# A change to a kernel

A Trainium2 kernel in raw Bass. Each change is traced through the code before it is run; then its result is given, and at the end why.

## The inputs

The reference program's inputs, by name, type and shape:

~~~text
x: float32 [4, 512, 256]
ctx_1024: float32 [4, 512, 256]
L0_ffn_kernel: bfloat16 [256, 256]
L0_ffn_input_scale: float32 [1]
L0_ffn_kernel_scale: float32 [1]
L0_ffn_bias: bfloat16 [256]
L1_xattn_Wq: float32 [256, 256]
L1_xattn_Wkv: float32 [512, 256]
L1_xattn_Wproj: float32 [256, 256]
L1_xattn_bproj: float32 [256]
L1_ffn_router_weight: float32 [8, 256]
L1_ffn_router_bias: float32 [8]
L1_ffn_gate_up_proj: float32 [8, 1024, 256]
L1_ffn_gate_up_proj_bias: float32 [8, 1024]
L1_ffn_down_proj: float32 [8, 256, 512]
L1_ffn_down_proj_bias: float32 [8, 256]
~~~

## The kernel

This version passes the check below. Parts that the changes do not touch are left out, as marked.

~~~python
from contextlib import ExitStack
import concourse.bass as bass
import math
import numpy as np
from concourse import mybir
F32, F16, BF16, I32 = mybir.dt.float32, mybir.dt.float16, mybir.dt.bfloat16, mybir.dt.int32
ALU, ACT, AX = mybir.AluOpType, mybir.ActivationFunctionType, mybir.AxisListType
P = 128
B, S, D = 4, 512, 256
H, HD = 16, 16
T = S // P
KD = D // P
NT = B * T
E, I = 8, 512
# ... lines 15 to 18 left out
QUADS = H // 4
# ... lines 20 to 24 left out
WS = 16.0
LIMIT, EPS = 7.0, 1e-5
# ... lines 27 to 38 left out
HI = B * S // P
# ... lines 40 to 43 left out
def need(eng, sem, value):
    if not (isinstance(value, int) and value <= 0):
        eng.wait_ge(sem, value)
def tables():
    pos = np.arange(S, dtype=np.float64)
    base = (np.arange(0, HD, 2) + 0.4 * HD) / (1.4 * HD)
    scale = base[None, :] ** (pos / 512.0)[:, None]
# ... lines 51 to 84 left out
    out["before"] = np.tile((np.arange(E)[None, :] < np.arange(E)[:, None]).astype(np.float32)[None], (P, 1, 1))
    out["route_consts"] = np.concatenate([out.pop(name).reshape(P, -1) for name, _ in ROUTE_CONSTS], axis=1)
    return out
def route_parts(consts, table=ROUTE_CONSTS):
    parts, at = {}, 0
# ... lines 90 to 95 left out
def list_parts(raw, raw_next):
# ... lines 97 to 99 left out
    at = [n_no // 2]
# ... lines 101 to 129 left out
def xattn_ffn_moe_kernel(nc, t, out):
# ... lines 131 to 136 left out
    with ExitStack() as both:
# ... lines 138 to 140 left out
        bias16, logit, ident16 = keep("bias16", [P, E, 8]), keep("logit", [P, NT, E]), keep("ident16", [P, P], F16)
# ... lines 142 to 147 left out
        with ExitStack() as early:
            prep = early_buffers(lambda name, shape, dt=F32: early.enter_context(nc.sbuf_tensor(name, shape, dt)))
# ... lines 150 to 168 left out
def load_expert(sp, t, raw, w_in, e):
    gu = t["gate_up_t"].rearrange("e (k p) j -> e p k j", k=KD)[e]
    sp.dma_start(raw[:, 0:GU].rearrange("p (k j) -> p k j", k=KD), gu).then_inc(w_in, 16)
    dn = t["down_t"].rearrange("e (k p) d -> e p k d", k=IT)[e]
    sp.dma_start(raw[:, GU:].rearrange("p (k d) -> p k d", k=IT), dn).then_inc(w_in, 16)
def phase_a(nc, t, out, stack0_d, stack1_d, max_d, x_d, xr_d, raw, raw_next, w, bias16, routing, ident16, prep):
    with ExitStack() as ctx:
# ... lines 176 to 187 left out
        lists = list_parts(raw, raw_next)
# ... lines 189 to 191 left out
        half_power = sb("half_power", [P, T])
        wp = sb("wp", [P, QUADS, D])
# ... lines 194 to 198 left out
        wr = [sb(f"wr{i}", [P, KD, E], F16) for i in range(2)]
        bn6, mv = ([prep[f"{n}_0"]] + [sb(f"{n}_{j}", [P, T, w_]) for j in range(1, 4)] for n, w_ in (("bn6", 6), ("mv", 2)))
        ve, rstd, neg_mean, shift = ([sb(f"{n}_{j}", [P, T]) for j in range(4)] for n in ("ve", "rstd", "neg_mean", "shift"))
        v1 = [sb(f"v1_{i}", [P, T, H, HD + 1]) for i in range(2)]
        sq1 = sb("sq1", [P, 2, HP, S], F16)
        kz1 = sb("kz1", [P, 2, HP, S], F16)
        neg_max = sb("neg_max", [P, T, 2, 2])
        max16 = sb("max16", [P, T, 2, 2, 2], F16)
        max_t = sb("max_t", [8, S], F16)
        p32 = sb("p32", [P, RING, 4, S])
        o_raw, o_t = sb("o_raw", [P, 2, S]), sb("o_t", [P, QUADS, S])
# ... lines 210 to 216 stand in the diff
        pv = ctx.enter_context(nc.psum_tensor("pv", [P, 2, 512], F32))
        w8a = x_a[:].rearrange("p t d -> p (t d)")[:, 0:KD * D]
        w8b = x_a[:].rearrange("p t d -> p (t d)")[:, KD * D:2 * KD * D]
        qa, qb = x_n[:].rearrange("p t d -> p (t d)"), x3[:].rearrange("p k n -> p (k n)")
        OUT_LN = 3
# ... lines 222 to 231 left out
        ln_bn, ln_mv, ln_ve, ln_rs, ln_out = ([sem(f"ln{j}_{n}") for j in range(4)] for n in ("bn", "mv", "ve", "rs", "out"))
# ... lines 233 to 241 left out
        r_out, r_take, r_back, r_add = (sem(f"r_{n}") for n in ("out", "take", "back", "add"))
# ... lines 243 to 249 left out
        st1_in = [sem(f"st1_in{i}") for i in range(QUADS)]
# ... lines 251 to 254 left out
        m_in = [sem(f"m_in{i}") for i in range(QUADS)]
# ... lines 256 to 260 left out
        den_mm, den_rec, den_spread, den_turn = (sem(f"den_{n}") for n in ("mm", "rec", "spread", "turn"))
        o_norm = sem("o_norm")
        x_bias = sem("x_bias")
        pr_mm, pr_x = sem("pr_mm"), sem("pr_x")
        row_hi, row_lo = sem("row_hi"), sem("row_lo")
        tr4, t4_ok = sem("tr4"), sem("t4_ok")
# ... lines 267 to 270 left out
        list_in, list_pre, list_step, list_low, list_mm, list_took = (sem(f"list_{n}") for n in ("in", "pre", "step", "low", "mm", "took"))
# ... lines 272 to 274 left out
        LAST = B - 1
        SLOTS = 2 * H
        halves, quads, chunks = range(2), range(QUADS), [(half, c) for half in range(2) for c in range(T)]
        twos = [(half, cc) for half in range(2) for cc in range(2)]
        tiles = [(q, pair, qt) for q in quads for pair in range(2) for qt in range(T)]
# ... lines 280 to 286 stand in the diff
        ARGS |= {name: quads for name in ("den", "den_rec", "den_spread", "den_turn", "max_copy", "max_split",
                                        "max_store", "max_turn", "o_norm", "o_take", "stack1")}
        ARGS |= {name: range(E) for name in ("w_load", "list_low", "list_rows")}
        ARGS |= {name: range(3) for name in ("normalise", "quantise", "root", "stats")}
        ARGS |= {name: twos for name in ("r_add", "r_back", "r_outs", "r_take")}
        ARGS |= {name: range(SLOTS) for name in ("exp", "score")}
        ARGS |= {name: pieces for name in ("w_high", "w_low")}
        ARGS |= {name: chunks for name in ("r_mask", "r_scores")}
        ARGS |= {name: tiles for name in ("max_reduce", "maxima")}
        ARGS |= {name: range(SLOTS // 2) for name in ("values",)}
        def all_steps():
            placed = [(place, (name, b, arg)) for name, batches in ORDER.items() for b, places in enumerate(batches)
                      for place, arg in zip(places, ARGS.get(name, (0,)))]
# ... lines 300 to 313 stand in the diff
        def banks_free(planned):
            order, done = [], set()
            filled = {"misc": [None, None], "sc": [None, None]}
            def emit(step):
# ... lines 318 to 324 stand in the diff
                            for reader in READ_IN[was[0]]:
                                emit((reader, was[1], was[2]))
                    filled[pair] += [step] * n
                done.add(step)
                order.append(step)
            for step in planned:
                emit(step)
            return order
# ... lines 333 to 339 stand in the diff
                if name in steps:
                    steps[name](b, arg)
        block = ctx.enter_context(nc.Block())
        @block.sync
        def _(sp):
# ... lines 345 to 353 left out
            def load_ctx_t(b):
                sp.dma_start(ctx_t[:], t["ctx_t"].rearrange("(k p) (b n) -> b p k n", k=KD, b=B)[b]).then_inc(ctx_t_in, 16)
# ... lines 356 to 362 left out
            for dst, name in ((wkv, "wkv_t"), (wq, "wq_t")):
                sp.dma_start(dst[:], t[name].rearrange("(k p) d -> p k d", k=KD)).then_inc(w_raw_in, 16)
# ... lines 365 to 406 left out
            def stack1(b, q):
                sp.wait_ge(st1_out[q // 2], (b + 1) * 4 * 16)
                need(sp, s_mm, b * 64 - 48 + q * 16)
                for w in range(2):
                    for par in range(2):
                        dst = (sq1 if w == 0 else kz1)[par * ROW:par * ROW + KR, q // 2, q % 2 * 2:q % 2 * 2 + 2]
                        sp.dma_start(dst, heads_of(stack1_d, w, q, QUADS, par)).then_inc(st1_in[q], 16)
            def max_store(b, q):
                sp.wait_ge(m_cp, b * QUADS + q + 1)
                need(sp, m_in[q], b * 32)
                sp.dma_start(max_d[q], max_t[:]).then_inc(m_out, 16)
                sp.wait_ge(m_out, (b * QUADS + q + 1) * 16)
# ... lines 419 to 433 left out
            def next_x(b, _):
                sp.wait_ge(ffn_x, (b + 1) * 2)
                sp.dma_start(x_d.rearrange("(b t) p d -> b p t d", b=B)[b], x_p[b % 2][:]).then_inc(x_mid, 16)
                if b + 2 < B:
                    sp.wait_ge(ln_out[2], b + 1)
                    sp.wait_ge(x_mid, (b + 1) * 16)
                    load_x(b + 2)
            def x_back_(b, _):
# ... lines 442 to 445 left out
                sp.dma_start(x_a[:], x_d.rearrange("(b t) p d -> b p t d", b=B)[b]).then_inc(x_back, 16)
# ... lines 447 to 453 stand in the diff
                if e == 0:
# ... lines 455 to 465 left out
            def list_load(b, _):
                sp.wait_ge(w_lo, EARLY_E * WP)
                sp.dma_start(lists["numbers"], t["list_no"]).then_inc(list_in, 16)
            run({"list_load": list_load, "share_store": share_store, "turn0_store": turn0_store, "stack0": stack0, "qk_store": qk_store, "stack1": stack1, "max_store": max_store,
                 "next_ctx": next_ctx, "next_ctx_t": next_ctx_t, "next_x": next_x, "x_back": x_back_, "out_store": out_store, "w_load": w_load})
            sp.wait_ge(share_out, LAST * 16)
            sp.wait_ge(x_out, B * 2 * 16)
        @block.gpsimd
        def _(pool):
            pool.memset(half_power[:], -0.5).then_inc(half_ok, 1)
# ... lines 476 to 480 left out
            def root(b, j):
                pool.wait_ge(ln_ve[j], 2 * b + 2)
                pool.tensor_tensor(rstd[j][:], ve[j][:], half_power[:], ALU.pow).then_inc(ln_rs[j], 1)
                pool.wait_ge(ln_rs[j], 2 * b + 1)
                pool.tensor_tensor(shift[j][:], neg_mean[j][:], rstd[j][:], ALU.mult).then_inc(ln_rs[j], 1)
# ... lines 486 to 499 left out
            def den_spread_(b, q):
                n = b * QUADS + q
                pool.wait_ge(den_rec, n + 1)
# ... lines 503 to 510 stand in the diff
            def centre(x, dst, b, j):
                act.wait_ge(ln_rs[j], 2 * b + 2)
                for i in range(T):
                    ins = act.activation(dst[:, i, :], x[:, i, :], ACT.Identity, bias=shift[j][:, i:i + 1],
                                         scale=rstd[j][:, i:i + 1])
                ins.then_inc(ln_out[j], 1)
            def normalise(b, j):
                if j == 0:
                    need(act, rot_q, b * 2 - 1)
                    centre(x_p[b % 2], x_r, b, j)
                if j == 2:
# ... lines 522 to 535 stand in the diff
                    need(act, st0_out[0], b * 4 * 16)
                    need(act, st0_out[1], b * 4 * 16)
                    need(act, r_out, b * 4)
                act.wait_ge(tr0, b * 4 + TURN0.index(arg) + 1)
                act.activation(t0[w][0][:, half, :], bank("turn0", arg), ACT.Copy).then_inc(t0_hi, 1)
            def state_low(b, half):
# ... lines 542 to 545 left out
                act.activation(state_s[0][:, half, :, :, 0:HD], heads(state), ACT.Copy).then_inc(state_hi, 1)
            def r_take_(b, arg):
# ... lines 548 to 551 left out
                act.activation(o_r[:, n % 2, :], bank("r_outs", arg), ACT.Copy).then_inc(r_take, 1)
            def linear_scale(b, u):
# ... lines 554 to 556 left out
                act.activation(y_a[:].rearrange("p t d -> p (t d)"), bank("linear", u), ACT.Copy,
                               scale=s_both[:, 0:1]).then_inc(ffn_y, 1)
            def turn3_take(b, k):
                act.wait_ge(tr3, b * 2 + k + 1)
                need(act, qk_mm, b * 4)
                act.activation(x3[:, k, :], bank("turn3", k), ACT.Copy).then_inc(t3_ok, 1)
            def qk_high(b, n):
                act.wait_ge(qk_mm, b * 4 + n + 1)
                need(act, st1_out[n % 2], (b * 4 + 2 * (n // 2)) * 16)
                act.activation(t1[0][:, n % 2, :], bank("qk", n), ACT.Copy).then_inc(qk_hi, 1)
            def v_take(b, u):
                act.wait_ge(v_mm, b * 2 + u + 1)
                need(act, pv_mm, (b - 1) * SLOTS // 2)
                act.activation(v1[b % 2][:, 2 * u:2 * u + 2, :, 0:HD],
                               bank("v", u).rearrange("p (t h d) -> p t h d", t=2, h=H),
                               ACT.Copy).then_inc(v_ok, 1)
            def exp(b, slot):
                n = b * SLOTS + slot
                for i in range(2):
# ... lines 576 to 578 left out
                    act.activation(p32[:, n // 2 % RING, 2 * (n % 2) + i, :], st[:, i, :], ACT.Exp, scale=QSCALE).then_inc(s_exp, 1)
            def o_take_(b, q):
# ... lines 581 to 590 stand in the diff
                    act.wait_ge(w_in[e % 2], (e // 2 + 1) * 2 * 16)
                cols = slice(i * WSTEP, (i + 1) * WSTEP)
                act.activation(w[0][:, e, cols], (raw, raw_next)[e % 2][:, cols], ACT.Copy, scale=WS).then_inc(w_hi, 1)
# ... lines 594 to 596 left out
            run({"route_exp": route_exp, "normalise": normalise, "normalise_a": normalise_a, "turn0_high": turn0_high, "state_low": state_low, "r_take": r_take_,
# ... lines 598 to 600 left out
        def _(dve):
# ... lines 602 to 619 left out
            def quantise_weights(b, _):
                dve.wait_ge(masks_in, 3 * 16)
                dve.tensor_copy(ident16[:], ident[:]).then_inc(const_ok, 1)
# ... lines 623 to 635 left out
            def variance(x, b, j):
                need(dve, ln_out[j], b)
                need(dve, ln_rs[j], 2 * b)
                for i in range(T):
                    ins = dve.bn_stats(bn6[j][:, i, :], x[:, i, :])
                ins.then_inc(ln_bn[j], 1)
                dve.wait_ge(ln_bn[j], b + 1)
                for i in range(T):
                    ins = dve.bn_aggr(mv[j][:, i, :], bn6[j][:, i, :])
                ins.then_inc(ln_mv[j], 1)
                dve.wait_ge(ln_mv[j], b + 1)
                dve.tensor_scalar(ve[j][:], mv[j][:, :, 1], EPS, None, ALU.add).then_inc(ln_ve[j], 1)
                dve.tensor_scalar(neg_mean[j][:], mv[j][:, :, 0], -1.0, None, ALU.mult).then_inc(ln_ve[j], 1)
# ... lines 649 to 656 left out
            def normalise(b, j):
                if j == 1:
                    dve.wait_ge(ln_rs[j], 2 * b + 1)
# ... lines 660 to 663 left out
                    ins.then_inc(ln_out[j], 1)
            def rotate(b, _):
# ... lines 666 to 669 left out
                two = lambda a: a[:].rearrange("p t (i two) -> p (t i) two", two=2)
# ... lines 671 to 693 left out
            def state_low(b, half):
                dve.wait_ge(state_hi, b * 2 + half + 1)
                dve.tensor_tensor(state_s[1][:, half, :, :, 0:HD], heads(state), state_s[0][:, half, :, :, 0:HD],
                                  ALU.subtract).then_inc(state_lo, 1)
# ... lines 698 to 704 left out
                    dve.tensor_tensor(rm[:, m % RM], bank("r_scores", arg, g).rearrange("p (h n) -> p h n", h=4),
                                      causal[:, None, :].to_broadcast([P, 4, P]), ALU.mult).then_inc(r_mask, 1)
            def r_add_(b, arg):
                half, cc = arg
                dve.wait_ge(r_back, b * 4 + half * 2 + cc + 1)
                xs = x_p[b % 2][:, 2 * cc:2 * cc + 2, half * P:(half + 1) * P].rearrange("p t (h d) -> p t h d", d=HD)
                back = bank("r_back", arg).rearrange("p (t h d) -> p t h d", t=2, d=2 * HD)[:, :, :, 0:HD]
                dve.tensor_tensor(xs, back, xs, ALU.add).then_inc(r_add, 1)
            def quantise(b, i):
# ... lines 714 to 719 left out
                if i == 0:
                    dve.wait_ge(ln_out[1], b + 1)
# ... lines 722 to 734 left out
            def copy_q(b, k):
                dve.wait_ge(xq_tr, b * 2 + k + 1)
                need(dve, ffn_mm, b * 2)
                dve.tensor_copy(xq_t[:, k, :], bank("turn_q", k)[:, 0:256].bitcast(BF16)).then_inc(xq_cp, 1)
            def linear_add(b, u):
# ... lines 740 to 745 left out
                xs = x_p[b % 2][:, 2 * u:2 * u + 2, :]
                dve.tensor_tensor(xs, xs, y_b[:], ALU.add).then_inc(ffn_x, 1)
            def qk_low(b, n):
                dve.wait_ge(qk_hi, b * 4 + n + 1)
                dve.tensor_tensor(t1[1][:, n % 2, :], bank("qk", n), t1[0][:, n % 2, :],
                                  ALU.subtract).then_inc(qk_lo, 1)
            def max_reduce(b, arg):
# ... lines 753 to 756 left out
                dve.tensor_reduce(neg_max[:, qt, :, pair], sc[:], AX.X, ALU.max, negate=True).then_inc(m_max, 1)
            def max_split(b, q):
# ... lines 759 to 763 left out
                dve.tensor_tensor(max16[:, :, :, 1, :], neg_max[:], max16[:, :, :, 0, :],
                                  ALU.subtract).then_inc(m_16, 1)
            def max_copy(b, q):
                n = b * QUADS + q
                dve.wait_ge(m_tr, n + 1)
                need(dve, m_out, n * 16)
                dve.tensor_copy(max_t[:], bank("max_turn", q)[0:8, 0:256].bitcast(F16)).then_inc(m_cp, 1)
            def den_rec_(b, q):
# ... lines 772 to 782 stand in the diff
            def o_add(b, u):
                dve.wait_ge(x_bias, b + 1)
# ... lines 785 to 796 stand in the diff
                                         1 / WS, bias_r[:, None, :].to_broadcast([P, T, E]), ALU.mult, ALU.add).then_inc(rt_ok, 1)
            def w_low(_, arg):
                e, i = arg
                dve.wait_ge(w_hi, e * WP + i + 1)
                cols = slice(i * WSTEP, (i + 1) * WSTEP)
                dve.scalar_tensor_tensor(w[1][:, e, cols], (raw, raw_next)[e % 2][:, cols], WS, w[0][:, e, cols],
                                         ALU.mult, ALU.subtract).then_inc(w_lo, 1)
            def counted(sem_, at):
# ... lines 805 to 827 left out
            def list_low_(b, e):
                need(dve, list_mm, e - LOW_HOT + 1)
                dve.tensor_tensor(lists["low_hot"][:, e % LOW_HOT], lists["low_no"],
                                  lists["low16"][:, e, None, :].to_broadcast([P, P, FIRST]), ALU.is_equal).then_inc(list_low, 1)
            def list_take(b, _):
                dve.wait_ge(list_mm, E)
                dve.tensor_copy(lists["rows_first"], sc[:, 1, 256:256 + E * HI]).then_inc(list_took, 1)
# ... lines 835 to 840 left out
                choose_experts(dve, done, logit[:, tiles_, :], route_const["before"], tmp, chosen[:, :, tiles_])
# ... lines 842 to 857 left out
        def _(pe):
# ... lines 859 to 864 left out
            def take(name, arg, read_by, i=0):
                last = read[bank_no[name, arg][0]]
                if last[0] is not None:
                    pe.wait_ge(*last[0])
                last[:] = [last[1], read_by]
                return bank(name, arg, i)
# ... lines 871 to 896 left out
            def r_scores(b, arg):
# ... lines 898 to 900 left out
                tok = slice(c * P, (c + 1) * P)
# ... lines 902 to 912 left out
            def r_outs(b, arg):
# ... lines 914 to 917 left out
                for c in range(2 * cc, 2 * cc + 2):
                    tok = slice(c * P, (c + 1) * P)
# ... lines 920 to 946 left out
            def linear(b, u):
                to = take("linear", u, (ffn_y, b * 2 + u + 1))
                pe.wait_ge(xq_cp, (b + 1) * 2)
                for i in range(2):
                    tok = slice((2 * u + i) * P, (2 * u + i + 1) * P)
# ... lines 952 to 955 left out
            def turn3(b, k):
# ... lines 957 to 959 left out
                pe.wait_ge(ln_out[2], b + 1)
# ... lines 961 to 972 left out
            def v(b, u):
# ... lines 974 to 977 left out
                for i in range(2):
                    tok = slice((2 * u + i) * P, (2 * u + i + 1) * P)
# ... lines 980 to 983 left out
            def maxima(b, arg):
# ... lines 985 to 994 left out
            def max_turn(b, q):
# ... lines 996 to 1004 left out
            def score(b, slot):
# ... lines 1006 to 1019 left out
            def values(b, n):
# ... lines 1021 to 1027 left out
                for i in range(4):
                    rows = slice(i * 32, i * 32 + HD + 1)
                    ins = pe.matmul(pv[rows, q % 2, :], v1[b % 2][:, kt, 4 * q + i, :],
# ... lines 1031 to 1069 stand in the diff
                to = take("route", 0, (rt_ok, b + 1))
                pe.wait_ge(t4_ok, (b + 1) * 2)
# ... lines 1072 to 1078 stand in the diff
                pe.wait_ge(m_cp, B * QUADS)
                pe.wait_ge(list_in, 16)
                pe.wait_ge(choose_step, LAST * CHOOSE_STEPS)
                pre = sc[:, 1, 0:E * (FIRST + 1)].rearrange("p (e t) -> p e t", e=E)
                pe.matmul(pre, lists["lower"], chosen[:, :, 0:FIRST + 1], start=True, stop=False, skip_group_check=True)
# ... lines 1084 to 1087 left out
            def list_rows(b, e):
                pe.wait_ge(list_low, e + 1)
                for i in range(FIRST):
                    ins = pe.matmul(sc[:, 1, 256 + e * HI:256 + (e + 1) * HI], lists["low_hot"][:, e % LOW_HOT, :, i],
                                    lists["high_token"][:, :, e * FIRST + i], start=(i == 0), stop=(i == FIRST - 1))
                ins.then_inc(list_mm, 1)
            run({"list_pre": list_pre_, "list_rows": list_rows, "quantise_weights": quantise_weights,
# ... lines 1095 to 1101 stand in the diff
W8_STEPS = 10
QUANT_STEPS = 7
CHOOSE_STEPS, WEIGH_STEPS = 7, 5
def phase_m(nc, t, out, xr_d, w, raw, raw_next, bias16, routing, ident16):
    with ExitStack() as ctx:
# ... lines 1107 to 1110 left out
        SPARE = E * HI
        GX = 4
        GROUPS = ((0, 1), (1, 2), (2, 4), (4, E))
        LAST = slice((B - 1) * T, B * T)
        logit, chosen, combine, consts, tmp, base = routing
        const = route_parts(consts)
        lists = list_parts(raw, raw_next)
# ... lines 1118 to 1158 left out
        def _(sp):
# ... lines 1160 to 1162 left out
            sp.dma_start(xr_d.rearrange("(t p) c -> p t c", p=P)[:, LAST, D:], combine[:, LAST, :]).then_inc(share_out, 16)
# ... lines 1164 to 1170 left out
        def _(act):
            def take_x(i):
                act.wait_ge(x_tr, i + 1)
                need(act, up_mm, 2 * (i - 1))
                act.activation(xt[:, i % 2].rearrange("p k h n -> p (k h n)"), tr_ps[:, i % 2, :].bitcast(F16),
                               ACT.Copy).then_inc(xt_ok, 1)
            def unit(n):
# ... lines 1178 to 1181 left out
                for q in range(2):
                    cols, it = slice(q * ROWS, (q + 1) * ROWS), 2 * half + q
                    ins = act.activation(glu[:, half, cols], gu_ps[:, 2 * half, cols], ACT.Gelu_apprx_sigmoid,
                                         bias=bias_now[:, i % 2, it:it + 1], scale=1 / WS)
                ins.then_inc(glu_ok, 1)
                act.wait_ge(up_mm, n + 1)
                for q in range(2):
                    cols, it = slice(q * ROWS, (q + 1) * ROWS), 2 * half + q
                    ins = act.activation(up[:, half, cols], gu_ps[:, 2 * half + 1, cols], ACT.Identity,
                                         bias=bias_now[:, i % 2, 4 + it:5 + it])
# ... lines 1192 to 1256 left out
        def _(dve):
# ... lines 1258 to 1283 left out
            def take_rows(g):
                first, last = GROUPS[g]
                at = slice(first * HI, last * HI)
# ... lines 1287 to 1311 left out
            def look_up(k, i, hi):
# ... lines 1313 to 1320 left out
            def list_rows(i):
                at = slice(0, 2) if i == 0 else bass.ds(look_up(0, i, SPARE + 2 * E - 2), 2)
# ... lines 1323 to 1353 left out
            def collect(i):
                at = slice(0, 1) if i == 0 else bass.ds(look_up(1, i, E - 1), 1)
# ... lines 1356 to 1395 left out
        def _(pe):
            WX = ((0, 0), (0, 1), (1, 0))
            regs = {}
            def look_up(i):
# ... lines 1400 to 1406 left out
            def weights(i, hl, cols):
                at = slice(0, 1) if i == 0 else bass.ds(regs[i], 1)
                return w[hl][:, at, cols].rearrange("p o c -> p (o c)")
            def turn_x(i):
# ... lines 1411 to 1434 left out
            def down(i):
# ... lines 1436 to 1438 left out
                for it in range(IT):
                    if it % 2 == 0:
                        pe.wait_ge(h_lo, 2 * i + it // 2 + 1)
                    for j, (wi, hi) in enumerate(WX):
                        for r in range(2):
                            ins = pe.matmul(dn_ps[:, i % 2, r * D:(r + 1) * D],
# ... lines 1445 to 1447 left out
                                            skip_group_check=True)
# ... lines 1449 to 1493 left out
LATE_FROM = 3
# ... lines 1495 to 1510 stand in the diff
     "next_ctx": ((76,), (200,), (462,)),
     "stack1": ((138, 147, 159, 165), (363, 381, 428, 487), (707, 713, 719, 801), (967, 979, 1005, 1054)),
     "next_ctx_t": ((39,), (153,), (507,)),
# ... lines 1514 to 1526 stand in the diff
     "qk_high": ((33, 38, 126, 135), (141, 160, 333, 352), (367, 388, 655, 673), (709, 723, 947, 960)),
     "r_take": ((50, 57, 71, 77), (167, 178, 192, 201), (411, 425, 445, 467), (726, 743, 777, 792)),
     "v_take": ((18, 22), (55, 59), (499, 508), (814, 822)),
     "linear_scale": ((105, 109), (276, 287), (575, 588), (878, 894)),
     "turn3_take": ((120, 122), (318, 324), (633, 645), (921, 926)),
     "exp": ((220, 222, 225, 239, 242, 248, 254, 257, 290, 295, 301, 308, 319, 328, 334, 341, 355, 372, 380, 391, 402,
        406, 423, 429, 436, 453, 458, 465, 470, 476, 482, 488), (513, 518, 522, 526, 530, 535, 542, 548, 582, 596,
        605, 610, 617, 623, 630, 638, 661, 668, 678, 690, 696, 701, 706, 712, 746, 755, 768, 772, 780, 790, 795, 802),
        (825, 830, 838, 841, 846, 850, 856, 865, 887, 895, 902, 906, 914, 924, 938, 944, 950, 963, 971, 978, 986, 992,
        1000, 1006, 1012, 1016, 1026, 1033, 1039, 1043, 1048, 1055), (1092, 1098, 1105, 1111, 1118, 1123, 1131, 1136,
# ... lines 1537 to 1545 stand in the diff
     "turn0_low": ((8, 15, 26, 30), (90, 97, 131, 140), (230, 244, 348, 366), (536, 558, 631, 646)),
     "state_sum": ((9, 20), (88, 104), (258, 322), (543, 570)),
# ... lines 1548 to 1563 left out
     "max_split": ((204, 265, 321, 392), (483, 557, 624, 714), (797, 866, 925, 987), (1049, 1106, 1178, 1240)),
     "max_copy": ((208, 269, 335, 395), (492, 560, 635, 717), (808, 870, 928, 994), (1053, 1112, 1188, 1245)),
# ... lines 1566 to 1574 stand in the diff
     "weigh": ((761,), (1028,), (1209,)),
     "turn0": ((6, 12, 21, 23), (87, 92, 125, 133), (226, 233, 338, 351), (510, 547, 622, 637)),
     "state": ((5, 17), (86, 101), (227, 316), (504, 563)),
     "r_scores": ((42, 44, 46, 49, 60, 64, 67, 70), (155, 157, 161, 166, 184, 186, 188, 191), (398, 403, 407, 410,
# ... lines 1579 to 1601 left out
     "values": ((224, 241, 253, 260, 300, 326, 332, 358, 379, 400, 421, 434, 463, 474, 480, 490), (521, 529, 539, 553,
        601, 615, 644, 651, 677, 695, 705, 742, 766, 788, 803, 805), (837, 845, 855, 869, 900, 913, 935, 949, 970,
        983, 998, 1010, 1024, 1037, 1046, 1059), (1103, 1117, 1130, 1141, 1158, 1183, 1197, 1207, 1232, 1244, 1255,
# ... lines 1605 to 1612 stand in the diff
        "L0_ffn_bias", "wq_t", "wkv_t", "wp_quads", "L1_xattn_bproj", "wr_t", "L1_ffn_router_bias", "gate_up_t",
# ... lines 1614 to 1640 left out
~~~

## The check

Each version is built for the chip and then run in the instruction-level simulator with its race detector on. The run must end, and the outputs must be finite and agree with the reference within bounds. A version can fail by a data race, a semaphore race, a deadlock, NaN or inf, wrong values, a read of memory that it has not written, or a refusal by the build. The simulator fills memory that was never written with NaN and refuses most reads of bytes that still belong to an earlier tile.

## Change 1, to the kernel above

~~~diff
--- before.py
+++ after.py
@@ -210,7 +210,7 @@
         rden, rden_rows = sb("rden", [P, T * 4]), sb("rden_rows", [P, T * P])
         x_a, x_an = sb("x_a", [P, T, D]), sb("x_an", [P, T, D])
         x_rows = sb("x_rows", [P, T, 2, D], F16)
-        x4 = x_an[:].rearrange("p t d -> p (t d)").bitcast(F16).rearrange("p (k h n) -> p k h n", k=KD, h=2)
+        x4 = x_an[:].rearrange("p t d -> p (t d)").bitcast(F16).rearrange("p (u k h n) -> p u k h n", u=2, k=KD, h=2)
         misc = ctx.enter_context(nc.psum_tensor("misc", [P, 2, 512], F32))
         sc = ctx.enter_context(nc.psum_tensor("sc", [P, 2, 512], F32))
         st = ctx.enter_context(nc.psum_tensor("st", [P, 2, 512], F32))
@@ -280,7 +280,8 @@
         pieces = [(e, i) for e in range(EARLY_E) for i in range(WP)]
         ARGS = {}
         ARGS |= {name: TURN0 for name in ("turn0", "turn0_high", "turn0_low", "turn0_store")}
-        ARGS |= {name: halves for name in ("copy_q", "linear", "linear_add", "linear_scale", "o_add", "o_proj",
+        ARGS |= {name: halves for name in ("normalise_a", "o_part", "o_rest", "root_a", "rows_high", "rows_low", "stats_a",
+                                        "copy_q", "linear", "linear_add", "linear_scale", "o_add", "o_proj",
                                         "stack0", "state", "state_low", "state_sum", "turn3", "turn3_take", "turn4",
                                         "turn4_take", "turn_q", "v", "v_take")}
         ARGS |= {name: range(4) for name in ("qk", "qk_high", "qk_low", "qk_store")}
@@ -300,14 +301,20 @@
             return [step for _, step in sorted(placed, key=lambda s: s[0])]
         BANKS = {"turn0": ("misc", 1), "state": ("misc", 1), "r_outs": ("misc", 1), "r_back": ("misc", 1), "turn_q": ("misc", 1),
                  "linear": ("misc", 1), "turn3": ("misc", 1), "qk": ("misc", 1), "v": ("misc", 1),
-                 "den": ("misc", 1), "den_turn": ("misc", 1), "o_proj": ("misc", 1), "turn4": ("misc", 1), "route": ("misc", 1),
+                 "den": ("misc", 1), "den_turn": ("misc", 1), "o_proj": ("misc", 1), "o_part": ("misc", 1), "turn4": ("misc", 1), "route": ("misc", 1),
                  "r_scores": ("sc", 2), "maxima": ("sc", 2), "max_turn": ("sc", 1)}
         READ_IN = {"turn0": ("turn0_high", "turn0_low"), "state": ("state_sum",), "r_outs": ("r_take",), "r_back": ("r_add",),
                    "turn_q": ("copy_q",), "linear": ("linear_scale",), "turn3": ("turn3_take",),
                    "qk": ("qk_high", "qk_low"), "v": ("v_take",), "den": ("den_rec",), "den_turn": ("o_norm",),
                    "o_proj": ("o_add",), "turn4": ("turn4_take",), "route": ("route_take",), "r_scores": ("r_mask",),
-                   "maxima": ("max_reduce",), "max_turn": ("max_copy",)}
+                   "maxima": ("max_reduce",), "max_turn": ("max_copy",),
+                   "o_part": ("o_add",)}
         bank_no = {}
+        def last_quad(b, q):
+            return (b, q) == (LAST, QUADS - 1)
+        def in_ring(step):
+            name, b, arg = step
+            return name in BANKS and not (name in ("den", "den_turn") and last_quad(b, arg))
         def bank(name, arg, i=0):
             pair, n = bank_no[name, arg]
             return (misc if pair == "misc" else sc)[:, (n + i) % 2, :]
@@ -318,7 +325,7 @@
                 if step in done:
                     return
                 name, b, arg = step
-                if name in BANKS:
+                if in_ring(step):
                     pair, n = BANKS[name]
                     for was in filled[pair][-2:][:n]:
                         if was is not None:
@@ -333,7 +340,7 @@
         def run(steps):
             used = {"misc": 0, "sc": 0}
             for name, b, arg in banks_free(all_steps()):
-                if name in BANKS:
+                if in_ring((name, b, arg)):
                     pair, n = BANKS[name]
                     bank_no[name, arg] = (pair, used[pair])
                     used[pair] += n
@@ -447,7 +454,7 @@
             def out_store(b, _):
                 sp.wait_ge(pr_x, (b + 1) * 2)
                 sp.dma_start(out.rearrange("(b t p) d -> b p t d", b=B, t=T)[b], x_a[:]).then_inc(x_out, 16)
-                sp.wait_ge(row_lo, b + 1)
+                sp.wait_ge(row_lo, (b + 1) * 2)
                 sp.dma_start(xr_d.rearrange("(b t p) d -> b p t d", b=B, t=T)[b][:, :, 0:D],
                              x_rows[:].rearrange("p t h d -> p t (h d)").bitcast(F32)).then_inc(x_out, 16)
             def w_load(_, e):
@@ -503,8 +510,12 @@
                 need(pool, den_turn, n)
                 pool.tensor_copy(rden_rows[:].rearrange("p (a r) -> p a r", r=32),
                                  rden[:, :, None].to_broadcast([P, T * 4, 32])).then_inc(den_spread, 1)
-            def root_a(b, _):
-                root(b, OUT_LN)
+            def root_a(b, u):
+                j, n, two = OUT_LN, 2 * b + u, slice(2 * u, 2 * u + 2)
+                pool.wait_ge(ln_ve[j], 2 * n + 2)
+                pool.tensor_tensor(rstd[j][:, two], ve[j][:, two], half_power[:, two], ALU.pow).then_inc(ln_rs[j], 1)
+                pool.wait_ge(ln_rs[j], 2 * n + 1)
+                pool.tensor_tensor(shift[j][:, two], neg_mean[j][:, two], rstd[j][:, two], ALU.mult).then_inc(ln_rs[j], 1)
             run({"root": root, "rotate_k": rotate_k, "den_spread": den_spread_, "root_a": root_a})
         @block.scalar
         def _(act):
@@ -522,14 +533,19 @@
                     need(act, tr3, b * 2)
                     act.wait_ge(quant, (b + 1) * QUANT_STEPS)
                     centre(x_p[b % 2], x_n, b, j)
-            def normalise_a(b, _):
+            def normalise_a(b, u):
+                j, n = OUT_LN, 2 * b + u
                 need(act, rt_mm, b)
-                centre(x_a, x_an, b, OUT_LN)
-            def rows_high(b, _):
-                act.wait_ge(ln_out[OUT_LN], b + 1)
-                need(act, tr4, b * 2)
+                act.wait_ge(ln_rs[j], 2 * n + 2)
+                for i in range(2 * u, 2 * u + 2):
+                    ins = act.activation(x_an[:, i, :], x_a[:, i, :], ACT.Identity, bias=shift[j][:, i:i + 1], scale=rstd[j][:, i:i + 1])
+                ins.then_inc(ln_out[j], 1)
+            def rows_high(b, u):
+                n = 2 * b + u
+                act.wait_ge(ln_out[OUT_LN], n + 1)
+                need(act, tr4, n - 1)
                 need(act, x_out, b * 2 * 16)
-                act.activation(x_rows[:, :, 0, :], x_an[:], ACT.Copy).then_inc(row_hi, 1)
+                act.activation(x_rows[:, 2 * u:2 * u + 2, 0, :], x_an[:, 2 * u:2 * u + 2, :], ACT.Copy).then_inc(row_hi, 1)
             def turn0_high(b, arg):
                 half, w = arg
                 if (half, w) == TURN0[0]:
@@ -581,10 +597,10 @@
                 act.wait_ge(pv_mm, b * SLOTS // 2 + 4 * (q + 1))
                 need(act, o_norm, b * QUADS + q - 1)
                 act.activation(o_raw[:, q % 2, :], pv[:, q % 2, :], ACT.Copy).then_inc(o_take, 1)
-            def turn4_take(b, k):
-                act.wait_ge(tr4, b * 2 + k + 1)
+            def turn4_take(b, u):
+                act.wait_ge(tr4, b * 2 + u + 1)
                 need(act, rt_mm, b)
-                act.activation(x4[:, k].rearrange("p h n -> p (h n)"), bank("turn4", k).bitcast(F16), ACT.Copy).then_inc(t4_ok, 1)
+                act.activation(x4[:, u].rearrange("p k h n -> p (k h n)"), bank("turn4", u).bitcast(F16), ACT.Copy).then_inc(t4_ok, 1)
             def w_high(_, arg):
                 e, i = arg
                 if i == 0:
@@ -772,11 +788,11 @@
                 n = b * QUADS + q
                 dve.wait_ge(den_mm, n + 1)
                 need(dve, den_spread, n)
-                dve.reciprocal(rden[:], bank("den", q)[:, 0:T * 4]).then_inc(den_rec, 1)
+                dve.reciprocal(rden[:], (sc[:, 0, :] if last_quad(b, q) else bank("den", q))[:, 0:T * 4]).then_inc(den_rec, 1)
             def o_norm_(b, q):
                 dve.wait_ge(den_turn, b * QUADS + q + 1)
                 need(dve, pr_mm, b * 2)
-                dve.tensor_tensor(o_t[:, q, :], bank("den_turn", q), o_raw[:, q % 2, :], ALU.mult).then_inc(o_norm, 1)
+                dve.tensor_tensor(o_t[:, q, :], sc[:, 0, :] if last_quad(b, q) else bank("den_turn", q), o_raw[:, q % 2, :], ALU.mult).then_inc(o_norm, 1)
             def x_bias_(b, _):
                 dve.wait_ge(x_back, (b + 1) * 16)
                 dve.tensor_tensor(x_a[:], x_a[:], biasp[:, None, :].to_broadcast([P, T, D]), ALU.add).then_inc(x_bias, 1)
@@ -785,12 +801,25 @@
                 dve.wait_ge(pr_mm, b * 2 + u + 1)
                 xs = x_a[:, 2 * u:2 * u + 2, :].rearrange("p t d -> p (t d)")
                 dve.tensor_tensor(xs, bank("o_proj", u), xs, ALU.add).then_inc(pr_x, 1)
-            def stats_a(b, _):
-                dve.wait_ge(pr_x, (b + 1) * 2)
-                variance(x_a, b, OUT_LN)
-            def rows_low(b, _):
-                dve.wait_ge(row_hi, b + 1)
-                dve.tensor_tensor(x_rows[:, :, 1, :], x_an[:], x_rows[:, :, 0, :], ALU.subtract).then_inc(row_lo, 1)
+            def stats_a(b, u):
+                j, n, two = OUT_LN, 2 * b + u, slice(2 * u, 2 * u + 2)
+                dve.wait_ge(pr_x, n + 1)
+                need(dve, ln_out[j], n - 1)
+                need(dve, ln_rs[j], 2 * (n - 1))
+                for i in range(2 * u, 2 * u + 2):
+                    ins = dve.bn_stats(bn6[j][:, i, :], x_a[:, i, :])
+                ins.then_inc(ln_bn[j], 1)
+                dve.wait_ge(ln_bn[j], n + 1)
+                for i in range(2 * u, 2 * u + 2):
+                    ins = dve.bn_aggr(mv[j][:, i, :], bn6[j][:, i, :])
+                ins.then_inc(ln_mv[j], 1)
+                dve.wait_ge(ln_mv[j], n + 1)
+                dve.tensor_scalar(ve[j][:, two], mv[j][:, two, 1], EPS, None, ALU.add).then_inc(ln_ve[j], 1)
+                dve.tensor_scalar(neg_mean[j][:, two], mv[j][:, two, 0], -1.0, None, ALU.mult).then_inc(ln_ve[j], 1)
+            def rows_low(b, u):
+                two = slice(2 * u, 2 * u + 2)
+                dve.wait_ge(row_hi, b * 2 + u + 1)
+                dve.tensor_tensor(x_rows[:, two, 1, :], x_an[:, two, :], x_rows[:, two, 0, :], ALU.subtract).then_inc(row_lo, 1)
             def route_take(b, _):
                 dve.wait_ge(rt_mm, b + 1)
                 dve.scalar_tensor_tensor(logit[:, b * T:(b + 1) * T, :], bank("route", 0)[:, 0:T * E].rearrange("p (t e) -> p t e", t=T),
@@ -1031,39 +1060,50 @@
                                     p32[:, n % RING, i, :], start=(kt == 0), stop=(kt == T - 1))
                 ins.then_inc(pv_mm, 1)
             def den(b, q):
-                if (b, q) != (LAST, QUADS - 1):
+                if not last_quad(b, q):
                     stay_awake(AWAKE["den"])
-                to = take("den", q, (den_rec, b * QUADS + q + 1))
+                to = sc[:, 0, :] if last_quad(b, q) else take("den", q, (den_rec, b * QUADS + q + 1))
                 pe.wait_ge(o_take, b * QUADS + q + 1)
                 for qt in range(T):
                     ins = pe.matmul(to[:, 4 * qt:4 * qt + 4], o_raw[:, q % 2, qt * P:(qt + 1) * P], pick[:],
                                     start=True, stop=True)
                 ins.then_inc(den_mm, 1)
             def den_turn_(b, q):
-                if (b, q) != (LAST, QUADS - 1):
+                if not last_quad(b, q):
                     stay_awake(AWAKE["den_turn"])
-                to = take("den_turn", q, (o_norm, b * QUADS + q + 1))
+                to = sc[:, 0, :] if last_quad(b, q) else take("den_turn", q, (o_norm, b * QUADS + q + 1))
                 pe.wait_ge(den_spread, b * QUADS + q + 1)
                 for qt in range(T):
                     ins = pe.transpose(to[:, qt * P:(qt + 1) * P], rden_rows[:, qt * P:(qt + 1) * P], ident[:])
                 ins.then_inc(den_turn, 1)
+            def project(to, u, quads):
+                for i in range(2):
+                    tok = slice((2 * u + i) * P, (2 * u + i + 1) * P)
+                    for q in quads:
+                        ins = pe.matmul(to[:, i * D:(i + 1) * D], o_t[:, q, tok], wp[:, q, :], start=(q == 0 and i == 0),
+                                        stop=(q == QUADS - 1), skip_group_check=True)
+                return ins
             def o_proj(b, u):
                 to = take("o_proj", u, (pr_x, b * 2 + u + 1))
                 pe.wait_ge(o_norm, (b + 1) * QUADS)
-                for i in range(2):
-                    tok = slice((2 * u + i) * P, (2 * u + i + 1) * P)
-                    for q in range(QUADS):
-                        ins = pe.matmul(to[:, i * D:(i + 1) * D], o_t[:, q, tok], wp[:, q, :],
-                                        start=(q == 0), stop=(q == QUADS - 1))
-                ins.then_inc(pr_mm, 1)
-            def turn4(b, k):
-                if k == 0:
+                project(to, u, range(QUADS)).then_inc(pr_mm, 1)
+            def o_part(b, u):
+                to = take("o_part", u, (pr_x, b * 2 + u + 1))
+                pe.wait_ge(o_norm, (b + 1) * QUADS - 1)
+                project(to, u, range(QUADS - 1))
+            def o_rest(b, u):
+                pe.wait_ge(o_norm, (b + 1) * QUADS)
+                project(bank("o_part", u), u, (QUADS - 1,)).then_inc(pr_mm, 1)
+            def turn4(b, u):
+                if u == 0:
                     stay_awake(AWAKE["turn4"])
-                to = take("turn4", k, (t4_ok, b * 2 + k + 1)).bitcast(F16)
-                pe.wait_ge(row_lo, b + 1)
-                for hl in range(2):
-                    for i in range(T):
-                        ins = pe.transpose(to[:, hl * S + i * P:hl * S + (i + 1) * P], x_rows[:, i, hl, k * P:(k + 1) * P], ident16[:])
+                to = take("turn4", u, (t4_ok, b * 2 + u + 1)).bitcast(F16)
+                pe.wait_ge(row_lo, b * 2 + u + 1)
+                for k in range(KD):
+                    for hl in range(2):
+                        for i in range(2):
+                            at = (2 * k + hl) * 2 * P + i * P
+                            ins = pe.transpose(to[:, at:at + P], x_rows[:, 2 * u + i, hl, k * P:(k + 1) * P], ident16[:])
                 ins.then_inc(tr4, 1)
             def route(b, _):
                 stay_awake(AWAKE["route"])
@@ -1072,7 +1112,7 @@
                 for i in range(T):
                     for j, (xi, wi) in enumerate(THREE):
                         for k in range(KD):
-                            ins = pe.matmul(to[:, i * E:(i + 1) * E], x4[:, k, xi, i * P:(i + 1) * P], wr[wi][:, k, :],
+                            ins = pe.matmul(to[:, i * E:(i + 1) * E], x4[:, i // 2, k, xi, i % 2 * P:(i % 2 + 1) * P], wr[wi][:, k, :],
                                             start=(j == 0 and k == 0), stop=(j == 2 and k == KD - 1))
                 ins.then_inc(rt_mm, 1)
             def list_pre_(b, _):
@@ -1095,7 +1135,7 @@
                  "turn0": turn0, "state": state_, "r_scores": r_scores, "r_outs": r_outs, "r_back": r_back_,
                  "turn_q": turn_q, "linear": linear, "turn3": turn3, "qk": qk, "v": v, "maxima": maxima,
                  "max_turn": max_turn, "score": score, "values": values, "den": den, "den_turn": den_turn_,
-                 "o_proj": o_proj, "turn4": turn4, "route": route})
+                 "o_proj": o_proj, "o_part": o_part, "o_rest": o_rest, "turn4": turn4, "route": route})
 TURN0 = ((0, 1), (1, 1), (0, 0), (1, 0))
 N_CONST = 11
 CONSTS = 5
@@ -1495,16 +1535,18 @@
 FIRST_BLOCK = [(B * S * TOPK - (E - e) * B * S) // ROWS for e in range(EARLY_E, E)]
 PLACE_STEPS = CHOOSE_STEPS + 6
 LOW_HOT = 4
-AWAKE = dict(r_scores=3, turn3=16, score=2, den=3, den_turn=6, o_proj=3, turn4=20, route=3, sums=8, lists=16, look_up=4, turn_x=2)
+AWAKE = dict(r_scores=3, turn3=16, score=2, den=3, den_turn=6, o_proj=3, turn4=4, route=3, sums=8, lists=16, look_up=4, turn_x=2)
 GLU_LIMIT = LIMIT / (1.0 + math.exp(-1.702 * LIMIT))
 ORDER = {
+     "o_part": ((), (), (), (1290.5, 1295.5)),
+     "o_rest": ((), (), (), (1303, 1304)),
      "list_load": ((), (), (), (1266.5,)),
      "list_pre": ((), (), (), (1288.1,)),
      "list_place": ((), (), (), (1288.2,)),
      "list_high": ((), (), (), (1288.3,)),
-     "list_low": ((), (), (), (1288.4, 1288.5, 1288.6, 1302.1, 1302.2, 1302.3, 1302.4, 1305.5)),
-     "list_rows": ((), (), (), (1297.5, 1300.4, 1300.5, 1304.1, 1304.2, 1304.3, 1304.4, 1305.6)),
-     "list_take": ((), (), (), (1307.5,)),
+     "list_low": ((), (), (), (1288.4, 1288.5, 1288.6, 1288.7, 1299.5, 1302.1, 1305.51, 1305.52)),
+     "list_rows": ((), (), (), (1297.5, 1300.4, 1300.5, 1301.5, 1304.1, 1304.2, 1305.53, 1305.54)),
+     "list_take": ((), (), (), (1306.75,)),
      "turn0_store": ((10, 16, 28, 32), (94, 99, 132, 144), (232, 249, 350, 377), (541, 561, 636, 658)),
      "stack0": ((36, 52), (142, 168), (369, 412), (653, 740)),
      "qk_store": ((37, 41, 128, 150), (174, 176, 346, 360), (495, 497, 669, 684), (817, 818, 953, 974)),
@@ -1514,13 +1556,13 @@
      "next_x": ((116,), (309,), (590,), (901,)),
      "max_store": ((210, 271, 336, 397), (493, 565, 640, 722), (810, 872, 931, 995), (1061, 1114, 1191, 1248)),
      "x_back": ((124,), (698,), (959,), (1214,)),
-     "out_store": ((662,), (939,), (1166,), (1312,)),
+     "out_store": ((662,), (939,), (1166,), (1306.71,)),
      "w_load": ((1011, 1013, 1079, 1087, 1125),),
      "share_store": ((765,), (1031,), (1215,)),
      "rotate_k": ((3,), (84,), (215,), (489,)),
      "root": ((1, 81, 113), (115, 209, 303), (312, 502, 593), (599, 809, 908)),
      "den_spread": ((279, 375, 443, 506), (585, 682, 758, 821), (881, 966, 1023, 1070), (1163, 1218, 1272, 1300)),
-     "root_a": ((632,), (917,), (1135,), (1308,)),
+     "root_a": ((632, 632.01), (917, 917.01), (1135, 1135.01), (1305.2, 1305.5)),
      "turn0_high": ((7, 14, 24, 27), (89, 95, 130, 137), (229, 238, 347, 364), (516, 552, 627, 642)),
      "normalise": ((2, 82, 114), (118, 213, 307), (315, 505, 598), (604, 812, 911)),
      "state_low": ((11, 25), (91, 107), (262, 330), (550, 573)),
@@ -1537,9 +1579,9 @@
         1142, 1150, 1159, 1170, 1181, 1189, 1198, 1204, 1222, 1228, 1234, 1239, 1246, 1251, 1256, 1260, 1265, 1269,
         1275, 1282, 1287, 1290, 1293, 1295)),
      "o_take": ((264, 362, 437, 494), (556, 664, 748, 807), (874, 955, 1014, 1065), (1149, 1211, 1268, 1297)),
-     "normalise_a": ((648,), (918,), (1144,), (1309,)),
-     "rows_high": ((652,), (929,), (1154,), (1310,)),
-     "turn4_take": ((671, 730), (942, 988), (1174, 1184), (1315, 1316)),
+     "normalise_a": ((648, 648.01), (918, 918.01), (1144, 1144.01), (1305.6, 1305.8)),
+     "rows_high": ((652, 652.01), (929, 929.01), (1154, 1154.01), (1305.7, 1306.0)),
+     "turn4_take": ((671, 730), (942, 988), (1174, 1184), (1306.65, 1306.9)),
      "w_high": ((1050, 1058, 1062, 1073, 1076, 1078, 1095, 1101, 1108, 1126, 1132, 1139, 1164, 1167, 1176),),
      "route_exp": ((751,), (1019,), (1206,)),
      "stats": ((0, 80, 111), (112, 207, 297), (305, 484, 591), (592, 804, 903)),
@@ -1566,9 +1608,9 @@
      "den_rec": ((278, 373, 442, 503), (581, 679, 756, 819), (879, 964, 1020, 1068), (1160, 1216, 1271, 1299)),
      "o_norm": ((288, 393, 454, 586), (612, 691, 763, 828), (886, 981, 1034, 1080), (1185, 1229, 1281, 1302)),
      "x_bias": ((134,), (721,), (989,), (1250,)),
-     "o_add": ((603, 618), (857, 871), (1093, 1099), (1305, 1306)),
-     "stats_a": ((625,), (909,), (1128,), (1307,)),
-     "rows_low": ((656,), (933,), (1162,), (1311,)),
+     "o_add": ((603, 618), (857, 871), (1093, 1099), (1305.0, 1305.3)),
+     "stats_a": ((625, 625.01), (909, 909.01), (1128, 1128.01), (1305.1, 1305.4)),
+     "rows_low": ((656, 656.01), (933, 933.01), (1162, 1162.01), (1306.5, 1306.7)),
      "route_take": ((738,), (1001,), (1199,), (1318,)),
      "w_low": ((1056, 1063, 1074, 1084, 1085, 1086, 1107, 1113, 1120, 1137, 1145, 1151, 1171, 1190, 1223),),
      "choose": ((739,), (1007,), (1201,)),
@@ -1605,8 +1647,8 @@
         1264, 1274, 1286, 1292, 1296)),
      "den": ((275, 368, 440, 498), (577, 675, 752, 813), (877, 958, 1018, 1067), (1153, 1212, 1270, 1298)),
      "den_turn": ((281, 387, 446, 580), (608, 687, 760, 826), (883, 977, 1027, 1072), (1173, 1221, 1276, 1301)),
-     "o_proj": ((587, 602), (832, 860), (1083, 1090), (1303, 1304)),
-     "turn4": ((660, 727), (937, 985), (1168, 1180), (1313, 1314)),
+     "o_proj": ((587, 602), (832, 860), (1083, 1090), ()),
+     "turn4": ((660, 727), (937, 985), (1168, 1180), (1306.6, 1306.8)),
      "route": ((732,), (993,), (1193,), (1317,)),
 }
 _INS = ["x", "ctx", "ctx_swapped", "ctx_t", "L0_ffn_kernel", "L0_ffn_input_scale", "L0_ffn_kernel_scale",
~~~

### Trace

1. The hunks, in diff order.
- `x4` gets a leading `u` axis over the same bytes of `x_an`.
- `ARGS` gives halves to `normalise_a`, `o_part`, `o_rest`, `root_a`, `rows_high`, `rows_low`, `stats_a`.
- `BANKS` and `READ_IN` gain `o_part` (misc, reader `o_add`). `last_quad` and `in_ring` take den and den_turn of (3,3) out of the ring.
- `banks_free` and `run` use `in_ring`.
- `out_store` waits `row_lo` at (b+1)*2.
- `root_a`, `normalise_a`, `rows_high`, `stats_a`, `rows_low` go by half, counting n = 2b+u on the `ln*[3]` semaphores and `row_hi`/`row_lo`.
- `turn4` and `turn4_take` go by token half; `route` indexes the new `x4`.
- `den_rec_`, `o_norm_`, `den`, `den_turn_` use `sc[:, 0, :]` for (3,3).
- `project`, `o_part`, `o_rest` appear. `o_proj` calls `project`, with start only at q=0, i=0.
- PE `run` gains the two names. `AWAKE["turn4"]` drops to 4. `ORDER` moves the tail of batch 3, and `o_proj` has `()` there.

2. Layout of `x4`. `x_an` holds 4*256 fp32 = 2048 F16 per partition; u=2, k=2, h=2, n=256 is 2048. Half u covers F16 1024u to 1024u+1023, exactly `x_an` tiles 2u and 2u+1. Does `turn4_take(b,0)` overwrite `x_an` data still wanted? It waits `tr4 >= 2b+1`, and that transpose waited `row_lo >= 2b+1`, so both readers of tiles 0 and 1 are done. The columns match too: `(2*k+hl)*256 + i*128` unpacks as k, h, n, and `route` reads `i // 2` and `i % 2 * P`.

3. Half counts. `stats_a` at n=0 gets non-positive thresholds; at n=2 it needs `ln_out >= 1` and `ln_rs >= 2`, which are half 0 of batch 0; at n=7 they are 6 and 12, half 1 of batch 2. `root_a` waits `ln_ve >= 2n+2`, 16 at the end, with 8*2 increments. `rows_high` at n needs `tr4 >= n-1`, so turn4 number n-2, the PE user of that half, has finished. `out_store` waits 8 at b=3, and `row_lo` receives 8. The counts agree.

4. Accumulation in `project`. With u=0, i=0, q=0 start clears the 2 KiB bank's bits; q=1 and q=2 add into columns 0:256. With i=1, q=0 start is False, but the bits of columns 256:512 are clear, so it overwrites, as the Trainium skill's PSUM page describes for groups sharing one `first_mm`. `o_rest` adds q=3 to both ranges without start. The sum is sound, provided nothing else writes that bank between.

5. The `sc` bank 0 detour. Could den(3,3) overwrite a row of maxima still being read? PE has already passed `pe.wait_ge(m_cp, B * QUADS)` in `list_pre_` at 1288.1, before den at 1298; DVE's last reductions precede the last copy. The list matmuls sit in `sc[:, 1`. `den_turn` waits `den_spread >= 16`, after `den_rec`. Those accesses are ordered.

6. Order around the lists. DVE `list_low(4)` at 1299.5 needs `list_mm >= 1`, from PE 1297.5. `list_low(5)` at 1302.1 needs 2, from 1300.4. `list_low(6)` and `list_low(7)` at 1305.51 and 1305.52 need 3 and 4, from 1300.5 and 1301.5. PE rows 4 and 5 at 1304.1 and 1304.2 need `list_low` 5 and 6. No cycle appears.

7. Bank numbers of the output projection. `run` stores `bank_no[name, arg] = (pair, used[pair])` only when an in-ring step of that name comes by. In batch 3 `o_proj` has `()`, so its entries stay those of batch 2. Which bank does the reader name? The line is `dve.tensor_tensor(xs, bank("o_proj", u), xs, ALU.add).then_inc(pr_x, 1)`, unchanged for every batch. Nothing in `bank` maps `o_proj` to `o_part`; `READ_IN` only steers ordering.

8. Could the stale number have the right parity by chance? Let o_proj(2,0) at 1083 have number n, and o_proj(2,1) at 1090 n+1. The misc steps that follow are: den(3,0) 1153 n+2; turn4 1168 n+3; den_turn 1173 n+4; turn4 1180 n+5; route 1193 n+6; den 1212 n+7; den_turn 1221 n+8; den 1270 n+9; den_turn 1276 n+10; o_part(3,0) 1290.5 n+11; o_part(3,1) 1295.5 n+12. The lists of r_outs, r_back, linear, turn_q, qk, v and turn3 are left out, but their printed consumers in batch 3 all sit at or before 960, apart from r_add and copy_q, which precede linear's use at 878. `banks_free` pulls only readers forward and these take no number.

9. So o_part(3,0) is in bank (n+1)%2 and o_part(3,1) in bank n%2. `o_add(3,0)` reads `bank("o_proj", 0)`, bank n%2, the one of o_part(3,1). `o_add(3,1)` reads bank (n+1)%2. Both halves are swapped.

10. Timing of that read. `o_add(3,0)` waits `pr_mm >= 3*2+0+1` = 7, met by `o_rest(3,0)`. PE issues `o_rest(3,1)` next, at 1304; its only wait is `o_norm >= 16`, already met. Its two matmuls write all of bank n%2 on 128 partitions and signal `pr_mm` = 8 only at the end. DVE meanwhile reads the same 512 columns on the strength of 7. The `x_bias` wait concerns only `x_a`. Nothing orders the read with the writes. The PSUM page also makes a TensorE write against a VectorE read of one bank and quadrant a collision.

11. Even if that read landed after the writes, `x_a` tiles 0 and 1 would get the projection of tokens 256 to 511 and the reverse, so batch 3 would be wrong. That comes later than the unordered access.

12. Weighing: the half counts, `x4` layout, split accumulation and detour through `sc` hold. The surviving fault is the stale name in `o_add`. The missing order between `o_rest(3,1)` and `o_add(3,0)` exists on every schedule, so the race detector should report it before any output comparison; wrong values rank second. The forecast is a data race in a misc PSUM bank in the last batch.

Verdict before the run: it fails with a data race (chance of passing: 3 in 100).

### Result

The version failed with a data race.

~~~text
PsumBankConflict: PSUM bank conflict (core 0): DVE READ(misc) and the earlier PE WRITE(misc) both use PSUM bank 0, partitions 0-31, and nothing orders them: the earlier instruction is PE instruction #2276 and engine DVE is only synchronized with PE instructions through #2274.
Prior Instruction I-6696 :  PE Matmult out=[dt.float32@misc_set+256:[[1024, 128], [1, 256]]] in=[dt.float32@wp_set+768:[[1024, 128], [1, 256]], dt.float32@o_t_set+1920:[[2048, 128], [1, 128]]] start_tensor_calc=False stop_tensor_calc=True tile_size=(128, 128) tile_position=(0, 0)  update:S[pr_mm]++1
Current Instruction I-3302 : DVE TensorTensor wait:S[pr_mm]>=7 out=[dt.float32@x_a_set:[[1024, 128], [1, 512]]] in=[dt.float32@misc_set:[[1024, 128], [1, 512]], dt.float32@x_a_set:[[1024, 128], [1, 512]]] op=AluOpType.add  update:S[pr_x]++1
~~~

## Trying a fix

Steps 7 to 10 found this fault. I-6696, writing misc+256 from o_t+1920, is the last matmul of `o_rest(3,1)`; I-3302 is `o_add(3,0)`, whose `pr_mm` 7 covers PE only through #2274. The repair must name `o_part`'s bank in batch 3.

~~~diff
--- before.py
+++ after.py
@@ -801,5 +801,5 @@
                 dve.wait_ge(pr_mm, b * 2 + u + 1)
                 xs = x_a[:, 2 * u:2 * u + 2, :].rearrange("p t d -> p (t d)")
-                dve.tensor_tensor(xs, bank("o_proj", u), xs, ALU.add).then_inc(pr_x, 1)
+                dve.tensor_tensor(xs, bank("o_part" if b == LAST else "o_proj", u), xs, ALU.add).then_inc(pr_x, 1)
             def stats_a(b, u):
                 j, n, two = OUT_LN, 2 * b + u, slice(2 * u, 2 * u + 2)
~~~

Every engine's `run` numbers `o_part` at 1290.5 and 1295.5, before `o_add`, so the new name gives the bank that `o_rest` completed. `pr_mm` 7 and 8 then cover the right half each, and `turn4` waits for the matching `pr_x` before reuse. No count or space changes. The remaining risk is a hidden second fault: a left-out `stay_awake` target might touch `sc` bank 0 or the open `o_part` banks. The printed later waits agree, so a pass is likely. Chance of passing: 88 in 100.

The patched version passed the check.

The pass confirms that `o_add` with the bank of `o_part` in batch 3 is ordered and gives values within bounds; the patched version was not run on a chip. The patch cures the fault and gives up no overlap and no part of the change. The forecast's doubt about where `stay_awake` writes was a guess at left-out lines; the run reported no conflict there. No other printed place needs mending.

## Why change 1 failed

The rule is in the code: `bank_no` keeps the last number stored under a name, and `bank` returns it however old it is. Before the change, `o_proj` ran at 1303 and 1304 of batch 3 and refreshed both entries before `o_add`. A chip would be harmed too (not run): the halves would be swapped even with lucky timing, and the Trainium skill's PSUM page makes such an overlap a `PSUM_COLLISION`.

The trace in hindsight. Steps 7 to 10 decided it, and they hold: the stale name, the count to n+11 and n+12, and `pr_mm` 7 against the writes of `o_rest(3,1)`.

Step 8 rested partly on left-out `ORDER` lists, inferring their places from printed readers; the message settles the parity, since `o_add(3,0)` reads the bank that I-6696 writes. The swapped projections of step 11 are gone from the patched version, because the same line removes them. Its pass also supports, in the simulator, the closings of steps 2 to 6.

To carry over. When a step is replaced by a new name for one batch only, look up every reader that finds its PSUM bank by the old name. Check that the entry is rewritten in that batch, and that the semaphore waited on covers the writer of the bank actually read.
